# Reordering the Vector engine's per-tile work in the second attention stage, with a matching wait on the Tensor engine

A Trainium2 kernel in raw Bass, reviewed for correctness before it was run.

## The reference

~~~python
import numpy as np
import jax
import jax.numpy as jnp
def _softmax(x, axis=-1):
    return jax.nn.softmax(x, axis=axis)
def _gelu(x):
    return jax.nn.gelu(x, approximate=True)
def _silu(x):
    return jax.nn.silu(x)
def _sigmoid(x):
    return jax.nn.sigmoid(x)
def _layernorm(x, axis=-1, eps=1e-05):
    m = jnp.mean(x, axis=axis, keepdims=True)
    v = jnp.var(x, axis=axis, keepdims=True)
    return (x - m) / jnp.sqrt(v + eps)
def _scatter_add(tgt, idx, src, axis=0):
    return tgt.at[idx].add(src)
def _segment_sum(src, seg, n):
    return jax.ops.segment_sum(src, seg, n)
kernel_name = 'mk_flamingo_gated_d2_seqx_r8_effa5f'
def setup_inputs(seed: int=0):
    np.random.seed(seed)
    _w = jnp.asarray
    def _rec_inputs():
        import jax
        import jax.numpy as jnp
        _rk = jax.random.key(seed)
        x = -0.000125 + 0.9999 * jax.random.normal(jax.random.fold_in(_rk, 1), (8, 128, 256), jnp.float32)
        _lenS = 128 - jax.random.randint(jax.random.fold_in(_rk, 7), (8,), 0, max(1, 128 // 4) + 1, jnp.int32)
        _lenS2 = 128 - jax.random.randint(jax.random.fold_in(_rk, 8), (8,), 0, max(1, 128 // 4) + 1, jnp.int32)
        _ctx_2048P = jax.random.normal(jax.random.fold_in(_rk, 11), (8, 16, 256), jnp.float32)
        _ctx_2048c = jax.random.dirichlet(jax.random.fold_in(_rk, 511), 0.3 * jnp.ones((16,), jnp.float32), (8, 128))
        _ctx_2048t = jnp.einsum('bsk,bkd->bsd', _ctx_2048c, _ctx_2048P)
        _ctx_2048t = _ctx_2048t * jax.lax.rsqrt(jnp.mean(jnp.square(_ctx_2048t)) + 1e-12) * 0.953939
        ctx_2048 = -0.000514642 + 1.00011 * (_ctx_2048t + 0.3 * jax.random.normal(jax.random.fold_in(_rk, 611), (8, 128, 256), jnp.float32))
        _validS = jnp.arange(128)[None, :] < _lenS[:, None]
        _validS2 = jnp.arange(128)[None, :] < _lenS2[:, None]
        _causal = jnp.tril(jnp.ones((128, 128), dtype=bool))
        mask_BxS2_bk0 = jnp.logical_not(jnp.broadcast_to(_validS2[:, :], (8, 128)))
        mask_BxS2_ik0 = jnp.where(jnp.broadcast_to(_validS2[:, :], (8, 128)), 0, 1).astype(jnp.int32)
        _g = jax.random.normal(jax.random.fold_in(_rk, 9001), (2, 2), jnp.float32)
        _g = jnp.sign(_g) * jnp.maximum(jnp.abs(_g), 1.0) + (_g == 0) * 1.0
        g_xattn = _g[0]
        g_ffn = _g[1]
        return (x, ctx_2048, mask_BxS2_bk0, mask_BxS2_ik0, g_xattn, g_ffn)
    x, ctx_2048, mask_BxS2_bk0, mask_BxS2_ik0, g_xattn, g_ffn = _rec_inputs()
    def _L0_xattn_setup():
        import jax, jax.numpy as jnp
        import numpy as np
        key = jax.random.key(seed)
        k1, k2, k3 = jax.random.split(key, 3)
        B, S, D, M = (8, 256, 256, 128)
        hidden_states = jax.random.normal(k1, (B, S, D), dtype=jnp.float32)
        memory_tokens = jax.random.normal(k2, (B, M, D), dtype=jnp.float32)
        memory_mask = jax.random.randint(k3, (B, M), 0, 2).astype(jnp.bool_)
        return {'hidden_states': hidden_states, 'memory_tokens': memory_tokens, 'memory_mask': memory_mask}
    _L0_xattn_all = _L0_xattn_setup()
    _L0_xattn_in = {k: v for k, v in _L0_xattn_all.items() if k in ()}
    del _L0_xattn_all
    def _L0_ffn_setup():
        import jax, jax.numpy as jnp
        import numpy as np
        D_MODEL = 256
        D_FF = 1024
        GSIZE = 64
        ACT_BITS = 8
        QB = 2 ** (ACT_BITS - 1) - 1
        EPS = 1e-05
        def _ste(x, q):
            return x + jax.lax.stop_gradient(q - x)
        def _quant_weight_1b(w):
            scale = jnp.mean(jnp.abs(w))
            return _ste(w, jnp.sign(w) * scale)
        def _quant_act(x):
            shp = x.shape
            xg = x.reshape(shp[:-1] + (shp[-1] // GSIZE, GSIZE))
            s = jnp.clip(jnp.max(jnp.abs(xg), axis=-1, keepdims=True), EPS, None)
            q = jnp.round(jnp.clip(xg * (QB / s), -QB, QB)) * (s / QB)
            return _ste(x, q.reshape(shp))
        def _bitlinear(x, w):
            return _quant_act(x) @ _quant_weight_1b(w).T
        key = jax.random.key(seed)
        kx, k1, k2, k3 = jax.random.split(key, 4)
        x = jax.random.normal(kx, (4, 256, D_MODEL), dtype=jnp.float32)
        w1 = jax.random.normal(k1, (D_FF, D_MODEL), dtype=jnp.float32) * 0.02
        w2 = jax.random.normal(k2, (D_FF, D_MODEL), dtype=jnp.float32) * 0.02
        w3 = jax.random.normal(k3, (D_MODEL, D_FF), dtype=jnp.float32) * 0.02
        return {'x': x, 'w1': w1, 'w2': w2, 'w3': w3}
    _L0_ffn_all = _L0_ffn_setup()
    _L0_ffn_in = {k: v for k, v in _L0_ffn_all.items() if k in ('w1', 'w2', 'w3')}
    del _L0_ffn_all
    def _L1_xattn_setup():
        import jax, jax.numpy as jnp
        import numpy as np
        import math
        H = 256
        NH = 16
        HD = H // NH
        EPS_LN = 1e-05
        RES_SCALE_MAX = 0.3
        def _nan_clean(x, lim=10000.0):
            return jnp.nan_to_num(x, nan=0.0, posinf=lim, neginf=-lim)
        key = jax.random.key(seed)
        ks = jax.random.split(key, 12)
        B, S, T = (4, 256, 32)
        std = 1.0 / math.sqrt(H)
        return {'hidden_states': jax.random.normal(ks[0], (B, S, H), jnp.float32), 'audio_tokens': jax.random.normal(ks[1], (B, T, H), jnp.float32), 'attention_mask': jax.random.randint(ks[2], (B, T), 0, 2, jnp.int32), 'Wq': jax.random.normal(ks[3], (H, H), jnp.float32) * std, 'bq': jnp.zeros((H,), jnp.float32), 'Wk': jax.random.normal(ks[4], (H, H), jnp.float32) * std, 'bk': jnp.zeros((H,), jnp.float32), 'Wv': jax.random.normal(ks[5], (H, H), jnp.float32) * std, 'bv': jnp.zeros((H,), jnp.float32), 'Wo': jax.random.normal(ks[6], (H, H), jnp.float32) * std, 'bo': jnp.zeros((H,), jnp.float32), 'ln_gamma': jnp.ones((H,), jnp.float32), 'ln_beta': jnp.zeros((H,), jnp.float32), 'residual_scale': jnp.float32(0.05)}
    _L1_xattn_all = _L1_xattn_setup()
    _L1_xattn_in = {k: v for k, v in _L1_xattn_all.items() if k in ('Wq', 'bq', 'Wk', 'bk', 'Wv', 'bv', 'Wo', 'bo', 'ln_gamma', 'ln_beta', 'residual_scale')}
    del _L1_xattn_all
    def _L1_ffn_setup():
        import jax, jax.numpy as jnp
        import numpy as np
        DIM_IN = 256
        DIM_HIDDEN = 1024
        key = jax.random.key(seed)
        k_x, k_g, k_u, k_d = jax.random.split(key, 4)
        s_in = 1.0 / np.sqrt(DIM_IN)
        s_hid = 1.0 / np.sqrt(DIM_HIDDEN)
        x = jax.random.normal(k_x, (4, 256, DIM_IN), dtype=jnp.float32)
        w_gate = jax.random.uniform(k_g, (DIM_HIDDEN, DIM_IN), jnp.float32, -s_in, s_in)
        w_up = jax.random.uniform(k_u, (DIM_HIDDEN, DIM_IN), jnp.float32, -s_in, s_in)
        w_down = jax.random.uniform(k_d, (DIM_IN, DIM_HIDDEN), jnp.float32, -s_hid, s_hid)
        return {'x': x, 'w_gate': w_gate, 'w_up': w_up, 'w_down': w_down}
    _L1_ffn_all = _L1_ffn_setup()
    _L1_ffn_in = {k: v for k, v in _L1_ffn_all.items() if k in ('w_gate', 'w_up', 'w_down')}
    del _L1_ffn_all
    return {'x': x, 'ctx_2048': ctx_2048, 'mask_BxS2_bk0': mask_BxS2_bk0, 'mask_BxS2_ik0': mask_BxS2_ik0, 'g_xattn': g_xattn, 'g_ffn': g_ffn, 'L0_ffn_w1': _L0_ffn_in['w1'], 'L0_ffn_w2': _L0_ffn_in['w2'], 'L0_ffn_w3': _L0_ffn_in['w3'], 'L1_xattn_Wq': _L1_xattn_in['Wq'], 'L1_xattn_bq': _L1_xattn_in['bq'], 'L1_xattn_Wk': _L1_xattn_in['Wk'], 'L1_xattn_bk': _L1_xattn_in['bk'], 'L1_xattn_Wv': _L1_xattn_in['Wv'], 'L1_xattn_bv': _L1_xattn_in['bv'], 'L1_xattn_Wo': _L1_xattn_in['Wo'], 'L1_xattn_bo': _L1_xattn_in['bo'], 'L1_xattn_ln_gamma': _L1_xattn_in['ln_gamma'], 'L1_xattn_ln_beta': _L1_xattn_in['ln_beta'], 'L1_xattn_residual_scale': _L1_xattn_in['residual_scale'], 'L1_ffn_w_gate': _L1_ffn_in['w_gate'], 'L1_ffn_w_up': _L1_ffn_in['w_up'], 'L1_ffn_w_down': _L1_ffn_in['w_down']}
def reference(x, ctx_2048, mask_BxS2_bk0, mask_BxS2_ik0, g_xattn, g_ffn, L0_ffn_w1, L0_ffn_w2, L0_ffn_w3, L1_xattn_Wq, L1_xattn_bq, L1_xattn_Wk, L1_xattn_bk, L1_xattn_Wv, L1_xattn_bv, L1_xattn_Wo, L1_xattn_bo, L1_xattn_ln_gamma, L1_xattn_ln_beta, L1_xattn_residual_scale, L1_ffn_w_gate, L1_ffn_w_up, L1_ffn_w_down):
    import jax
    import jax.numpy as jnp
    def _L0_xattn_ref(hidden_states, memory_tokens, memory_mask):
        import jax, jax.numpy as jnp
        import numpy as np
        B, S, D = hidden_states.shape
        scale = 1.0 / jnp.sqrt(jnp.asarray(D, hidden_states.dtype))
        scores = jnp.einsum('bsd,bmd->bsm', hidden_states, memory_tokens) * scale
        neg_inf = jnp.asarray(-1e+30, scores.dtype)
        scores = jnp.where(memory_mask[:, None, :], scores, neg_inf)
        attn = jax.nn.softmax(scores, axis=-1)
        readout = jnp.einsum('bsm,bmd->bsd', attn, memory_tokens)
        valid_b = jnp.any(memory_mask, axis=-1)
        out = jnp.where(valid_b[:, None, None], readout, jnp.zeros_like(readout))
        return out
    def _L0_ffn_ref(x, w1, w2, w3):
        import jax, jax.numpy as jnp
        import numpy as np
        D_MODEL = 256
        D_FF = 1024
        GSIZE = 64
        ACT_BITS = 8
        QB = 2 ** (ACT_BITS - 1) - 1
        EPS = 1e-05
        def _ste(x, q):
            return x + jax.lax.stop_gradient(q - x)
        def _quant_weight_1b(w):
            scale = jnp.mean(jnp.abs(w))
            return _ste(w, jnp.sign(w) * scale)
        def _quant_act(x):
            shp = x.shape
            xg = x.reshape(shp[:-1] + (shp[-1] // GSIZE, GSIZE))
            s = jnp.clip(jnp.max(jnp.abs(xg), axis=-1, keepdims=True), EPS, None)
            q = jnp.round(jnp.clip(xg * (QB / s), -QB, QB)) * (s / QB)
            return _ste(x, q.reshape(shp))
        def _bitlinear(x, w):
            return _quant_act(x) @ _quant_weight_1b(w).T
        h = jax.nn.silu(_bitlinear(x, w1)) * _bitlinear(x, w2)
        return _bitlinear(h, w3)
    def _L1_xattn_ref(hidden_states, audio_tokens, attention_mask, Wq, bq, Wk, bk, Wv, bv, Wo, bo, ln_gamma, ln_beta, residual_scale):
        import jax, jax.numpy as jnp
        import numpy as np
        import math
        H = 256
        NH = 16
        HD = H // NH
        EPS_LN = 1e-05
        RES_SCALE_MAX = 0.3
        def _nan_clean(x, lim=10000.0):
            return jnp.nan_to_num(x, nan=0.0, posinf=lim, neginf=-lim)
        B, S, _ = hidden_states.shape
        T = audio_tokens.shape[1]
        hs = _nan_clean(hidden_states).astype(jnp.float32)
        at = _nan_clean(audio_tokens).astype(jnp.float32)
        def proj(x, W, b, L):
            y = x @ W.T + b
            return y.reshape(B, L, NH, HD).transpose(0, 2, 1, 3)
        q = _nan_clean(proj(hs, Wq, bq, S))
        k = _nan_clean(proj(at, Wk, bk, T))
        v = _nan_clean(proj(at, Wv, bv, T))
        scale = max(math.sqrt(HD), 1e-08)
        scores = jnp.einsum('bhsd,bhtd->bhst', q, k) / scale
        scores = jnp.clip(scores, -50.0, 50.0)
        scores = jnp.nan_to_num(scores, nan=0.0, posinf=50.0, neginf=-50.0)
        attend = (attention_mask.astype(jnp.float32) > 0.5)[:, None, None, :]
        scores = jnp.where(attend, scores, -10000.0)
        scores = jnp.clip(scores, -50.0, 50.0)
        probs = jax.nn.softmax(scores, axis=-1)
        probs = jnp.nan_to_num(probs, nan=0.0, posinf=1.0, neginf=0.0)
        probs = probs / (probs.sum(axis=-1, keepdims=True) + 1e-08)
        ctx = jnp.einsum('bhst,bhtd->bhsd', probs, v)
        ctx = ctx.transpose(0, 2, 1, 3).reshape(B, S, H)
        delta = _nan_clean(ctx @ Wo.T + bo)
        rs = jnp.clip(residual_scale, 0.0, RES_SCALE_MAX)
        delta = rs * delta
        mu = delta.mean(axis=-1, keepdims=True)
        var = jnp.mean((delta - mu) ** 2, axis=-1, keepdims=True)
        delta = (delta - mu) / jnp.sqrt(var + EPS_LN) * ln_gamma + ln_beta
        return delta
    def _L1_ffn_ref(x, w_gate, w_up, w_down):
        import jax, jax.numpy as jnp
        import numpy as np
        DIM_IN = 256
        DIM_HIDDEN = 1024
        gate = jnp.einsum('bsd,hd->bsh', x, w_gate)
        up = jnp.einsum('bsd,hd->bsh', x, w_up)
        gated = jax.nn.silu(gate) * up
        return jnp.einsum('bsh,dh->bsd', gated, w_down)
    x = x + jnp.tanh(g_xattn[0]) * _L0_xattn_ref(_layernorm(x, axis=-1), ctx_2048, mask_BxS2_bk0)
    x = x + jnp.tanh(g_ffn[0]) * _L0_ffn_ref(_layernorm(x, axis=-1), L0_ffn_w1, L0_ffn_w2, L0_ffn_w3)
    x = x + jnp.tanh(g_xattn[1]) * _L1_xattn_ref(_layernorm(x, axis=-1), ctx_2048, mask_BxS2_ik0, L1_xattn_Wq, L1_xattn_bq, L1_xattn_Wk, L1_xattn_bk, L1_xattn_Wv, L1_xattn_bv, L1_xattn_Wo, L1_xattn_bo, L1_xattn_ln_gamma, L1_xattn_ln_beta, L1_xattn_residual_scale)
    x = x + jnp.tanh(g_ffn[1]) * _L1_ffn_ref(_layernorm(x, axis=-1), L1_ffn_w_gate, L1_ffn_w_up, L1_ffn_w_down)
    return x
_drawn_inputs = setup_inputs
def setup_inputs(seed=0):
    import zlib
    import numpy as np
    out = dict(_drawn_inputs(seed))
    spreads = {'g_ffn': (-1.0, 0.6),
     'L1_xattn_bq': (0.0, 0.279),
     'L1_xattn_bk': (0.0, 0.8),
     'L1_xattn_bv': (0.0, 0.1),
     'L1_xattn_bo': (0.0, 0.1),
     'L1_xattn_ln_gamma': (1.0, 0.2),
     'L1_xattn_ln_beta': (0.0, 0.1)}
    factors = {'L0_ffn_w1': 5.587, 'L0_ffn_w2': 5.087, 'L0_ffn_w3': 5.126}
    for name, (base, spread) in spreads.items():
        noise = np.random.default_rng([zlib.crc32(name.encode()), seed]).standard_normal(out[name].shape)
        drawn = base * np.exp(spread * noise) if base else spread * noise
        out[name] = jnp.asarray(drawn.astype(out[name].dtype))
    for name, factor in factors.items():
        out[name] = (out[name] * factor).astype(out[name].dtype)
    return out
~~~

## The kernel before

This version passed the check below.

Parts that the change does not touch are left out, as marked.

~~~python
import math
from contextlib import ExitStack
import concourse.bass as bass
from concourse import mybir
P = 128
NT = 8
D = 256
DC = D // P
FF = 1024
FC = FF // P
HALF = FF // 2
GS = 64
NH = 16
HD = D // NH
HB32 = 32
CT4 = P // HB32
HPC = P // HD
TG = 512
NG = NT * P // TG
TPG = TG // P
QB = 127.0
Q_EPS = 1e-5
LN_EPS = 1e-5
NEG = 1e30
MAGIC = 1.5 * 2.0 ** 23
CLIP = 50.0
EXP_HI = math.exp(CLIP)
EXP_LO = math.exp(-CLIP)
RES_MAX = 0.3
# ... lines 30 to 33 left out
ALU = mybir.AluOpType
ACT = mybir.ActivationFunctionType
AX = mybir.AxisListType
# ... lines 37 to 41 left out
def pipeline(eng, step, lag=1, lead=1, first=None):
    first = lag + 1 if first is None else first
    pairs = (NT - lead - first) // 2
    for t in range(first):
# ... lines 46 to 51 left out
def gated_block(nc, x, ctx, ctx_t, mask_b, mask_i, scalars, w0_in, w3_0, wqkvo, bq, bk, bv, bo,
                gamma, beta, w1_in, wd_1, ident_in, heads_in, out):
    with ExitStack() as stack:
        def sb(name, shape, dt=F32):
            return stack.enter_context(nc.sbuf_tensor(name, shape, dt))
        def sem(name):
            return stack.enter_context(nc.semaphore(name))
        X = sb("X", [P, NT, D])
        CTX = sb("CTX", [P, NT, D])
        CTXT = sb("CTXT", [P, DC, NT * P])
        MASK8 = sb("MASK8", [P, NT, P], U8)
        MASKS = sb("MASKS", [P, 2, NT, P])
        MASKF = MASKS[:, 0, :, :]
        MASKB = MASKS[:, 1, :, :]
        MASKI = sb("MASKI", [P, NT], I32)
        SC_HI = sb("SC_HI", [P, NT])
        GATES = sb("GATES", [P, 5])
        TANHG = sb("TANHG", [P, 4])
        VG = sb("VG", [P, NT])
        ident = sb("ident", [P, P])
        HM = sb("HM", [P, HPC])
        ONES = sb("ONES", [P, P])
        WARM = sb("WARM", [P, 1])
        MHALF = sb("MHALF", [P, 1])
        WRAW = sb("WRAW", [P, 3, DC * FF])
        SGN = sb("SGN", [P, 3, DC * FF], F32R)
        ABSP = sb("ABSP", [P, 3 * NT])
        ABSS = sb("ABSS", [P, 3])
        WSC = sb("WSC", [P, 3])
        WHI = sb("WHI", [P, 3, DC * FF], F32R)
        WLO = sb("WLO", [P, 3, DC * FF], F32R)
        WQK = sb("WQK", [P, 4, DC, D])
        BQ = sb("BQ", [P, DC])
        BK = sb("BK", [P, DC])
        BV = sb("BV", [P, D])
        BO = sb("BO", [P, D])
        GAM = sb("GAM", [P, D])
        BET = sb("BET", [P, D])
        RES = sb("RES", [P, 1])
        ST = sb("ST", [P, 2, 6])
        MV = sb("MV", [P, 2, 2])
        STA = sb("STA", [P, NT, 6])
        MVA = sb("MVA", [P, NT, 2])
        EPSV = sb("EPSV", [P, 2])
        MVS = sb("MVS", [P, NT, 2])
        RSTD = sb("RSTD", [P, NT])
# ... lines 98 to 101 left out
        CARRY = sb("CARRY", [P, 2])
        XH = sb("XH", [P, 2, D])
        HT = sb("HT", [P, 2, DC, P])
        SM = sb("SM", [P, 2, P])
        NMX = sb("NMX", [P, 2])
        EX = sb("EX", [P, 2, P])
        SUM = sb("SUM", [P, 2])
        RC = sb("RC", [P, 1])
        RR = sb("RR", [P, 1])
        ET = sb("ET", [P, 2, P])
        XSD = sb("XSD", [P, 2, 4])
        XR = sb("XR", [P, 4])
        XV = sb("XV", [P, D])
        XQ = sb("XQ", [P, 2, D])
        XQH = sb("XQH", [P, 2, DC, P], F32R)
        XQL = sb("XQL", [P, 2, DC, P], F32R)
        SIL = sb("SIL", [P, 2, HALF])
        HBQ = sb("HBQ", [P, 4, FF])
        HB = HBQ[:, 0:2, :]
        HSD = sb("HSD", [P, 2, FF // GS])
        HR = sb("HR", [P, 2, FF // GS])
        HQ = HBQ[:, 2:4, :]
        HQH = sb("HQH", [P, FC, P], F32R)
        HQL = sb("HQL", [P, FC, P], F32R)
        CT = sb("CT", [P, 2, DC, P])
        KT = sb("KT", [P, 2, DC, P])
        V1 = sb("V1", [P, 2, NH, HB32])
        ONE2 = sb("ONE2", [P, 2, HB32])
        KTA = MASKS[:].rearrange("p a t n -> p (a t n)").rearrange("p (t c n) -> p t c n", t=NT,
                                                                    c=DC)
        VA = CTX
        QT = sb("QT", [P, DC, P])
        QM = [WRAW[:, p, :].rearrange("p (c h n) -> p c h n", c=DC, h=HPC) for p in range(2)]
        PR = HBQ[:].rearrange("p (b a) n -> p b (a n)", b=2)
        RD = sb("RD", [P, D])
        OT = sb("OT", [P, D])
        DL = sb("DL", [P, D])
        XD = sb("XD", [P, D])
        D2 = sb("D2", [P, D])
        HTH = SGN[:, 0, :].rearrange("p (c n) -> p c n", c=DC)
        HTL = SGN[:, 1, :].rearrange("p (c n) -> p c n", c=DC)
        GUH = SGN[:, 2, 0:2 * TG].rearrange("p (b n) -> p b n", b=2)
        GUL = SGN[:, 2, 2 * TG:4 * TG].rearrange("p (b n) -> p b n", b=2)
        SG = WRAW[:, 2, 0:2 * TG].rearrange("p (b n) -> p b n", b=2)
        GU = WRAW[:, 2, 2 * TG:4 * TG].rearrange("p (b n) -> p b n", b=2)
        PB = [stack.enter_context(nc.psum_tensor(f"PB{i}", [P, 512], F32)) for i in range(8)]
# ... lines 148 to 155 left out
        def flat(W):
            return W[:].rearrange("p m n -> p (m n)")
        def q_heads(eng, ops, t, p, c, done):
            eng.wait_ge(c_qe, 2 * t + 2)
            need(eng, c_s, 4 * (t - 1))
            ops.tensor_tensor(QM[p][:, c, :, :],
# ... lines 162 to 180 left out
        (b_xd, b_xq, b_xh, b_xl, b_gu, b_sil, b_h, b_am, b_sd, b_r, b_v, b_w, b_hq, b_ht, b_hh,
         b_hl, b_y) = (sem("b_" + n) for n in ("xd", "xq", "xh", "xl", "gu", "sil", "h", "am",
                                               "sd", "r", "v", "w", "hq", "ht", "hh", "hl", "y"))
        (c_ct, c_kv, c_kt, c_va, c_kp, c_v, c_ht, c_q, c_qe, c_qd, c_qp, c_s, c_ex, c_p, c_dn, c_pv, c_rd,
         c_o, c_dl, c_de, c_st, c_mv, c_ve, c_r2, c_d2, c_xb) = (
            sem("c_" + n) for n in ("ct", "kv", "kt", "va", "kp", "v", "ht", "q", "qe", "qd", "qp", "s",
# ... lines 187 to 221 left out
        def _(pool):
# ... lines 223 to 293 left out
            def step_c(t, p):
                if live(t + 1):
                    q_heads(pool, nc.gpsimd, t + 1, 1 - p, 1, c_qp)
                    v_tile(t + 1, 1 - p)
                if live(t):
# ... lines 299 to 308 left out
            pool.wait_ge(w_lo, NT)
            q_heads(pool, nc.gpsimd, 0, 0, 1, c_qp)
            pool.wait_ge(set_c, 1)
            pool.wait_ge(set_pool, 8)
# ... lines 313 to 318 left out
        def _(dve):
# ... lines 320 to 332 left out
            def stats(t, p, m):
                stats_sum(t, p, m)
                stats_mean(p, m)
                stats_eps(t, p, m)
            def norm(t, p, stage):
                n = t + stage * NT
                need(dve, xt_done, n - 1)
                if stage == 0:
                    dve.wait_ge(rstd_ready, 1 if isinstance(t, int) and t < NT // 2 else 2)
                else:
                    dve.wait_ge(rstd_ready, n - NT + 3)
                nc.vector.tensor_scalar(XH[:, p, :], X[:, t, :], MVS[:, bass.ds(t, 1), 0],
                                        RSTD[:, bass.ds(t, 1)], ALU.subtract, ALU.mult
                                        ).then_inc(ln_done, 1)
            for half in range(2):
# ... lines 348 to 357 left out
                nc.vector.tensor_tensor(MVS[:, th, :], MVA[:, th, :],
                                        EPSV[:].unsqueeze(1).broadcast_to([P, NT // 2, 2]),
                                        ALU.add).then_inc(ve_ready, 1)
            norm(0, 0, 0)
            norm(1, 1, 0)
            dve.wait_ge(ld["mask"], 16)
            nc.vector.tensor_copy(MASKF, MASK8[:]).then_inc(set_dve, 1)
# ... lines 365 to 372 left out
            def step_a(t, p):
# ... lines 374 to 394 left out
                if live(t + 2):
                    norm(t + 2, p, 0)
                if live(t - 1):
                    dve.wait_ge(a_rc, 2 * t)
# ... lines 399 to 410 left out
            def quant_x(t, p):
                norm(t, p, 1)
                xg = XH[:, p, :].rearrange("p (g s) -> p g s", s=GS)
                xv = XV[:].rearrange("p (g s) -> p g s", s=GS)
# ... lines 415 to 426 left out
                dve.wait_ge(b_xd, 5 * t + 4)
                nc.vector.tensor_scalar(XV[:], XV[:], MAGIC, -MAGIC, ALU.add, ALU.add
                                        ).then_inc(b_xd, 1)
                dve.wait_ge(b_xd, 5 * t + 5)
                nc.vector.tensor_tensor(XQ[:, p, :].rearrange("p (g s) -> p g s", s=GS), xv,
                                        XSD[:, p, :].unsqueeze(2).broadcast_to(bc), ALU.mult
                                        ).then_inc(b_xq, 1)
            quant_x(0, 0)
            step_a(NT, 0)
            step_a(NT + 1, 1)
            def lo_x(t, p):
                dve.wait_ge(b_xh, t + 1)
                nc.vector.tensor_tensor(XQL[:, p, :, :].rearrange("p c n -> p (c n)"),
                                        PB[4][:, 0:D],
                                        XQH[:, p, :, :].rearrange("p c n -> p (c n)").bitcast(F32),
                                        ALU.subtract).then_inc(b_xl, 1)
            def hidden(t, p, half):
                h = HB[:, p, half * HALF:(half + 1) * HALF]
                gs = slice(half * HALF // GS, (half + 1) * HALF // GS)
                n = 2 * t + half
                dve.wait_ge(b_sil, n + 1)
                need(dve, b_hq, n - 3)
                nc.vector.scalar_tensor_tensor(
                    out=h, in0=PB[2 * half + 1][:], scalar=WSC[:, 1:2],
                    in1=SIL[:, half, :], op0=ALU.mult, op1=ALU.mult).then_inc(b_h, 1)
                dve.wait_ge(b_h, n + 1)
                nc.vector.tensor_reduce(HSD[:, p, gs], h.rearrange("p (g s) -> p g s", s=GS),
                                        AX.X, ALU.max, apply_absolute_value=True
                                        ).then_inc(b_am, 1)
                dve.wait_ge(b_am, n + 1)
                nc.vector.tensor_scalar(HSD[:, p, gs], HSD[:, p, gs], Q_EPS, 1.0 / QB,
                                        ALU.max, ALU.mult).then_inc(b_sd, 1)
                dve.wait_ge(b_sd, n + 1)
                nc.vector.reciprocal(HR[:, p, gs], HSD[:, p, gs]).then_inc(b_r, 1)
            def update_b(u, p):
                dve.wait_ge(b_y, 2 * u + 2)
                nc.vector.scalar_tensor_tensor(
                    out=X[:, u, :], in0=PB[7][:, 0:D], scalar=WSC[:, 2:3], in1=X[:, u, :],
                    op0=ALU.mult, op1=ALU.add).then_inc(x_done, 1)
            def lo_h(u, k):
                dve.wait_ge(b_hh, 2 * u + k + 1)
                js = slice(4 * k, 4 * k + 4)
                nc.vector.tensor_tensor(HQL[:, js, :].rearrange("p c n -> p (c n)"), PB[5 + k][:],
                                        HQH[:, js, :].rearrange("p c n -> p (c n)").bitcast(F32),
                                        ALU.subtract).then_inc(b_hl, 1)
            def step_b(t, p):
                if live(t + 1):
                    quant_x(t + 1, 1 - p)
                if live(t):
                    hidden(t, p, 0)
                if live(t - 1):
                    lo_h(t - 1, 0)
                if live(t - 2):
                    update_b(t - 2, p)
                if live(t):
                    hidden(t, p, 1)
                if live(t + 1):
                    lo_x(t + 1, 1 - p)
                if live(t - 2):
                    stats(t - 2, p, t - 2 + NT)
                if live(t - 1):
                    lo_h(t - 1, 1)
            dve.wait_ge(w_abs, NT)
            nc.vector.tensor_reduce(ABSS[:], ABSP[:].rearrange("p (m n) -> p m n", m=3), AX.X, ALU.add).then_inc(wsum, 1)
            dve.wait_ge(wsum, 2)
            nc.vector.tensor_scalar(WSC[:], PB[0][:, 0:3], 1.0 / (D * FF), None, ALU.mult
                                    ).then_inc(wsc, 1)
            dve.wait_ge(wsc, 1)
            nc.vector.tensor_scalar(WSC[:, 2:3], WSC[:, 2:3], TANHG[:, 2:3], None, ALU.mult
                                    ).then_inc(wsc, 1)
            lo_x(0, 0)
            dve.wait_ge(ld["bias"], 16 * 8)
            n0 = 3
            nc.vector.tensor_scalar(SC_HI[:], MASKI[:], 0.5, None, ALU.is_gt).then_inc(set_dve, 1)
            nc.vector.tensor_scalar(RES[:], GATES[:, 4:5], 0.0, RES_MAX, ALU.max, ALU.min
                                    ).then_inc(set_dve, 1)
            dve.wait_ge(set_dve, n0 + 2)
            nc.vector.tensor_scalar(SC_HI[:], SC_HI[:], EXP_HI, EXP_LO, ALU.mult, ALU.max
                                    ).then_inc(set_dve, 1)
            nc.vector.tensor_scalar(BO[:], BO[:], RES[:], None, ALU.mult).then_inc(set_dve, 1)
            nc.vector.tensor_scalar(GAM[:], GAM[:], TANHG[:, 1:2], None, ALU.mult
                                    ).then_inc(set_dve, 1)
            nc.vector.tensor_scalar(BET[:], BET[:], TANHG[:, 1:2], None, ALU.mult
                                    ).then_inc(set_c, 1)
            dve.wait_ge(set_dve, n0 + 5)
            dve.wait_ge(wsc, 2)
            pipeline(dve, step_b, lag=0, first=3)
            norm(0, 0, 2)
            norm(1, 1, 2)
            lo_h(NT - 1, 0)
            update_b(NT - 2, 0)
            dve.wait_ge(w_lo, NT)
            q_heads(dve, nc.vector, 0, 0, 0, c_qd)
            lo_h(NT - 1, 1)
            stats(NT - 2, 0, 2 * NT - 2)
            update_b(NT - 1, 1)
            stats(NT - 1, 1, 2 * NT - 1)
            def norm_d(u):
                need(dve, d_t, u)
                dve.wait_ge(rstd_ready, u + 2 * NT + 3)
                nc.vector.tensor_scalar(XD[:], X[:, u, :], MVS[:, bass.ds(u, 1), 0],
                                        RSTD[:, bass.ds(u, 1)], ALU.subtract, ALU.mult
                                        ).then_inc(d_ln, 1)
            def lo_d(u):
                dve.wait_ge(d_hh, u + 1)
                nc.vector.tensor_tensor(HTL[:, :, bass.ds(u * P, P)],
                                        PB[4][:, 0:D].rearrange("p (c n) -> p c n", c=DC),
                                        HTH[:, :, bass.ds(u * P, P)].bitcast(F32), ALU.subtract
                                        ).then_inc(d_hl, 1)
            def step_c(t, p):
                if live(t):
                    dve.wait_ge(c_ex, 4 * t + 4)
                    nc.vector.tensor_scalar(PR[:, p, :], PR[:, p, :], SC_HI[:, bass.ds(t, 1)],
                                            EXP_LO, ALU.min, ALU.max).then_inc(c_p, 1)
                if live(t + 1):
                    q_heads(dve, nc.vector, t + 1, 1 - p, 0, c_qd)
                if live(t - 2):
                    norm_d(t - 2)
                if live(t - 1):
                    dve.wait_ge(c_dn, t)
                    nc.vector.reciprocal(RD[:], PB[7][:, 0:D]).then_inc(c_rd, 1)
                if live(t + 2):
                    norm(t + 2, p, 2)
                if live(t - 1):
                    dve.wait_ge(c_rd, t)
                    dve.wait_ge(c_pv, t)
                    need(dve, c_dl, t - 1)
                    nc.vector.tensor_tensor(OT[:], PB[6][:, 0:D], RD[:], ALU.mult
                                            ).then_inc(c_o, 1)
                    dve.wait_ge(c_dl, t)
                    nc.vector.scalar_tensor_tensor(
                        out=DL[:], in0=PB[5][:, 0:D], scalar=RES[:], in1=BO[:],
                        op0=ALU.mult, op1=ALU.add).then_inc(c_de, 1)
                    bn_wait(c_de, t, 0)
                    nc.vector.bn_stats(ST2[:], DL[:]).then_inc(c_st, 1)
                    bn_wait(c_st, t, 1)
                    nc.vector.bn_aggr(MV2[:], ST2[:]).then_inc(c_mv, 1)
                    dve.wait_ge(c_mv, t)
                    nc.vector.tensor_scalar(VE2[:], MV2[:, 1:2], LN_EPS, None, ALU.add
                                            ).then_inc(c_ve, 1)
                if live(t - 2):
                    lo_d(t - 2)
                if live(t - 1):
                    nc.vector.scalar_tensor_tensor(
                        out=D2[:], in0=DL[:], scalar=MV2[:, 0:1], in1=GAM[:],
                        op0=ALU.subtract, op1=ALU.mult).then_inc(c_d2, 1)
                    dve.wait_ge(c_d2, t)
                    dve.wait_ge(c_r2, t)
                    dve.wait_ge(c_xb, t)
                    nc.vector.scalar_tensor_tensor(
                        out=X[:, t - 1, :], in0=D2[:], scalar=RSTD2[:], in1=X[:, t - 1, :],
                        op0=ALU.mult, op1=ALU.add).then_inc(x_done, 1)
                    stats(t - 1, 1 - p, t - 1 + 2 * NT)
            pipeline(dve, step_c, lag=2, lead=2, first=2)
            with dve.Fori(0, NG) as g:
                for j in range(FC):
                    n = FC * g + j
                    b = j % 2
                    dve.wait_ge(d_sil, n + 1)
                    nc.vector.tensor_tensor(GU[:, b, :], SG[:, b, :], PB[2 * b + 1][:], ALU.mult
                                            ).then_inc(d_g, 1)
                    dve.wait_ge(d_gh, n + 1)
                    if j >= 2:
                        dve.wait_ge(d_dn, n - 1)
                    nc.vector.tensor_tensor(GUL[:, b, :], GU[:, b, :],
                                            GUH[:, b, :].bitcast(F32), ALU.subtract
                                            ).then_inc(d_gl, 1)
                dve.wait_ge(d_dn, FC * g + FC)
                for k in range(TPG):
                    t = TPG * g + k
                    nc.vector.scalar_tensor_tensor(
                        out=X[:, t, :], in0=PB[6 + k // 2][:, (k % 2) * D:(k % 2 + 1) * D],
                        scalar=TANHG[:, 3:4], in1=X[:, t, :], op0=ALU.mult, op1=ALU.add
                        ).then_inc(x_done, 1)
        @block.scalar
        def _(act):
            act.dma_start(ident[:], ident_in).then_inc(ld["ident"], 16)
            act.dma_start(MASK8[:], mask_b.partition_broadcast(P)).then_inc(ld["mask"], 16)
            act.dma_start(GATES[:], scalars.partition_broadcast(P)).then_inc(ld["small"], 16)
            act.wait_ge(ld["small"], 16)
            nc.scalar.activation(TANHG[:], GATES[:, 0:4], ACT.Tanh).then_inc(set_act, 1)
            def warm(func):
                nc.scalar.activation(WARM[:], TANHG[:, 0:1], func).then_inc(set_act, 1)
                warm.count += 1
                act.wait_ge(set_act, warm.count)
            warm.count = 1
            def copy_ht(t, p, bank, ready, used, done, base=0):
                act.wait_ge(ready, t + base + 1)
                need(act, used, t - 1)
                nc.scalar.copy(HT[:, p, :, :].rearrange("p c n -> p (c n)"), PB[bank][:, 0:D]
                               ).then_inc(done, 1)
            def sign_slice(t):
                s = bass.ds(t * 3 * D, 3 * D)
                nc.scalar.activation(flat(SGN)[:, s], flat(WRAW)[:, s], ACT.Sign
                                     ).then_inc(w_sgn, 1)
                for k in range(3):
                    s = bass.ds(t * 3 * D + k * D, D)
                    mm = nc.scalar.activation(flat(WHI)[:, s], flat(WRAW)[:, s],
                                              ACT.Abs, accum_out=ABSP[:, bass.ds(3 * t + k, 1)])
                mm.then_inc(w_abs, 1)
            def step_a(t, p):
                if live(t):
                    act.wait_ge(a_mx, t + 1)
                    need(act, a_te, t - 1)
                    need(act, a_rc, 2 * t - 2)
                    nc.scalar.activation(EX[:, p, :], SM[:, p, :], ACT.Exp,
                                         bias=NMX[:, p:p + 1], accum_out=SUM[:, p:p + 1]
                                         ).then_inc(a_ex, 1)
                if live(t + 2):
                    copy_ht(t + 2, p, p, xt_done, a_sc, a_ht)
                if live(t):
                    act.wait_ge(a_te, t + 1)
                    need(act, a_ro, t - 1)
                    nc.scalar.copy(ET[:, p, :], PB[4 + p][:, 0:P]).then_inc(a_et, 1)
                if isinstance(t, int) and t == 1:
                    act.wait_ge(ld["w0"], 16)
                if isinstance(t, int) and t == 2:
                    act.wait_ge(ld["w3"], 16)
                if live(t - 1):
                    sign_slice(t - 1)
            copy_ht(0, 0, 0, xt_done, a_sc, a_ht)
            copy_ht(1, 1, 1, xt_done, a_sc, a_ht)
            pipeline(act, step_a, lag=1, lead=2, first=3)
            def hi_x(t, p):
                act.wait_ge(xt_done, t + NT + 1)
                need(act, b_gu, 2 * (t - 1))
                nc.scalar.copy(XQH[:, p, :, :].rearrange("p c n -> p (c n)"), PB[4][:, 0:D]
                               ).then_inc(b_xh, 1)
            def kv_out(t):
                act.wait_ge(c_kv, t + 1)
                for c in range(DC):
                    nc.scalar.activation(KTA[:, bass.ds(t, 1), c, :],
                                         PB[5][:, c * P:(c + 1) * P].unsqueeze(1),
                                         ACT.Identity, bias=BK[:, c:c + 1]).then_inc(c_kt, 1)
                nc.scalar.copy(VA[:, bass.ds(t, 1), :], PB[5][:, D:2 * D].unsqueeze(1)
                               ).then_inc(c_va, 1)
            def hi_slice(t):
                if isinstance(t, int) and t == 0:
                    act.wait_ge(ld["w1"], 16)
                    act.wait_ge(ld["wd"], 16)
# ... lines 667 to 672 left out
            def q_out(t):
                act.wait_ge(c_q, t + 1)
                need(act, c_qd, t)
                need(act, c_qp, t)
                for c in range(DC):
                    nc.scalar.activation(QT[:, c, :], PB[4][:, D + c * P:D + (c + 1) * P],
                                         ACT.Identity, bias=BQ[:, c:c + 1]).then_inc(c_qe, 1)
            def silu(t, half):
                act.wait_ge(b_gu, 2 * t + half + 1)
# ... lines 682 to 760 left out
        def _(pe):
# ... lines 762 to 825 left out
                if isinstance(u, int) and u == 0:
                    pe.wait_ge(x_done, NT)
                pe.wait_ge(b_hq, 2 * u + k + 1)
                need(pe, b_hl, 2 * u - 1 + k)
                if k == 0:
                    pe.wait_ge(c_va, u + 1)
                for j in range(4):
                    at = (4 * k + j) * P
                    mm = nc.tensor.transpose(PB[5 + k][:, j * P:(j + 1) * P],
                                             HQ[:, p, at:at + P], ident[:])
                mm.then_inc(b_ht, 1)
            def kv(t, p):
                pe.wait_ge(c_ct, t + 1)
                need(pe, b_hl, 2 * t - 1)
                for hc in range(DC):
                    for c in range(DC):
                        nc.tensor.matmul(PB[5][:, hc * P:(hc + 1) * P],
                                         WQK[:, 1, c, hc * P:(hc + 1) * P], CT[:, p, c, :],
                                         start=(c == 0), stop=(c == DC - 1))
                for c in range(DC):
                    mm = nc.tensor.matmul(PB[5][:, D:2 * D], CT[:, p, c, :], WQK[:, 2, c, :],
                                          start=(c == 0), stop=(c == DC - 1))
                mm.then_inc(c_kv, 1)
            def step_b(t, p):
                if live(t):
                    pe.wait_ge(b_xl, t + 1)
                    gate_up(t, p, 0)
                if live(t - 1):
                    transpose_hq(t - 1, 1 - p, 0)
                if live(t - 2):
                    down_b(t - 2, 1)
                if live(t):
                    gate_up(t, p, 1)
                if live(t + 1):
                    transpose_xq(t + 1, 1 - p)
                if live(t - 1):
                    transpose_hq(t - 1, 1 - p, 1)
                if live(t):
                    kv(t, p)
                if live(t - 1):
                    down_b(t - 1, 0)
            pe.wait_ge(a_et, NT)
            transpose_xq(0, 0)
            pe.wait_ge(wsum, 1)
            nc.tensor.matmul(PB[0][:, 0:3], ONES[:], ABSS[:], start=True, stop=True
                             ).then_inc(wsum, 1)
            pe.wait_ge(w_sgn, NT)
            pe.wait_ge(wsc, 1)
            pe.wait_ge(a_mk, NT)
            pe.wait_ge(ld["qk"], 16)
            pipeline(pe, step_b, lag=0, first=3)
            def xt_c(t, p):
                pe.wait_ge(ln_done, t + 1 + 2 * NT)
                need(pe, c_qe, 2 * t)
                transpose_x(XH[:, p, :], 4, xt_done)
            def q(t, p):
                pe.wait_ge(c_ht, t + 1)
                need(pe, c_d2, t - 2)
                for hc in range(DC):
                    for c in range(DC):
                        mm = nc.tensor.matmul(PB[4][:, D + hc * P:D + (hc + 1) * P],
                                              WQK[:, 0, c, hc * P:(hc + 1) * P], HT[:, p, c, :],
                                              start=(c == 0), stop=(c == DC - 1))
                mm.then_inc(c_q, 1)
            def heads(bank, parts, p):
                for c in range(DC):
                    for e in range(2):
                        for j in range(CT4):
                            h = HPC * c + 2 * j + e
                            mm = nc.tensor.matmul(
                                PB[bank][HB32 * j:HB32 * (j + 1), c * P:(c + 1) * P],
                                parts(h), PR[:, p, h * P:(h + 1) * P],
                                start=(e == 0), stop=(e == 1))
                return mm
            def scores(t, p):
                pe.wait_ge(c_qd, t + 1)
                pe.wait_ge(c_qp, t + 1)
                pe.wait_ge(c_kp, t + 1)
                for b in range(4):
                    need(pe, c_ex, 4 * t - 3 + b)
                    h0 = 4 * b % HPC
                    nc.tensor.matmul(PB[b][:], KT[:, p, 4 * b // HPC, :],
                                     QM[p][:, 4 * b // HPC, h0:h0 + 4, :],
                                     start=True, stop=True).then_inc(c_s, 1)
            def step_c(t, p):
                if live(t) and not (isinstance(t, int) and t == 0):
                    scores(t, p)
                if live(t + 1):
                    q(t + 1, 1 - p)
                if live(t - 1):
                    pe.wait_ge(c_p, t)
                    need(pe, c_rd, t - 1)
                    heads(7, lambda h: ONE2[:, h % 2, :], 1 - p).then_inc(c_dn, 1)
                    pe.wait_ge(c_v, 2 * t)
                    need(pe, c_o, t - 1)
                    heads(6, lambda h: V1[:, 1 - p, h, :], 1 - p).then_inc(c_pv, 1)
                if live(t + 2):
                    xt_c(t + 2, p)
                if live(t - 1):
                    pe.wait_ge(c_o, t)
                    need(pe, c_de, t - 1)
                    for c in range(DC):
                        mm = nc.tensor.matmul(PB[5][:, 0:D], OT[:, c * P:(c + 1) * P],
                                              WQK[:, 3, c, :], start=(c == 0),
                                              stop=(c == DC - 1))
                    mm.then_inc(c_dl, 1)
                if live(t - 2):
                    pe.wait_ge(d_ln, t - 1)
                    if live(t + 2):
                        pe.wait_ge(c_ht, t + 3)
                    transpose_x(XD[:], 4, d_t)
            pe.wait_ge(b_xl, NT)
            xt_c(0, 0)
            transpose_hq(NT - 1, 1, 0)
            q(0, 0)
            down_b(NT - 2, 1)
            transpose_hq(NT - 1, 1, 1)
            down_b(NT - 1, 0)
            xt_c(1, 1)
            pe.wait_ge(b_h, 2 * NT)
            scores(0, 0)
            down_b(NT - 1, 1)
            pe.wait_ge(b_hl, 2 * NT)
            pe.wait_ge(x_done, 2 * NT)
            pipeline(pe, step_c, lag=2, lead=2, first=2)
            pe.wait_ge(c_ex, 4 * NT)
            pe.wait_ge(w_lo, NT)
            def down(j, g):
                n = FC * g + j
                b = j % 2
                pe.wait_ge(d_gl, n + 1)
                if j == 0:
                    pe.wait_ge(x_done, TPG * g + 3 * NT)
                for k in range(TPG):
                    ts = slice(k * P, (k + 1) * P)
                    terms = ((GUH, WHI), (GUH, WLO), (GUL, WHI))
                    for i, (act_part, w_part) in enumerate(terms):
                        mm = nc.tensor.matmul(
                            PB[6 + k // 2][:, (k % 2) * D:(k % 2 + 1) * D],
                            act_part[:, b, ts], wdown(w_part, j),
                            start=(j == 0 and i == 0 and k % 2 == 0),
                            stop=(j == FC - 1 and i == 2), skip_group_check=True)
                mm.then_inc(d_dn, 1)
            with pe.Fori(0, NG) as g:
                pe.wait_ge(d_hl, TPG * g + TPG)
                for j in range(FC):
                    n = FC * g + j
                    b = j % 2
                    if j >= 2:
                        pe.wait_ge(d_g, n - 1)
                    for m in range(2):
                        terms = ((HTH, WHI), (HTL, WHI), (HTH, WLO))
                        for c in range(DC):
                            for i, (act_part, w_part) in enumerate(terms):
                                mm = nc.tensor.matmul(
                                    PB[2 * b + m][:], wcol(w_part, m, c, j),
                                    act_part[:, c, bass.ds(g * TG, TG)],
                                    start=(c == 0 and i == 0), stop=(c == DC - 1 and i == 2))
                    mm.then_inc(d_gu, 1)
                    if j >= 1:
                        down(j - 1, g)
                down(FC - 1, g)
def kernel(**inputs):
    import numpy as np
    import concourse.bacc as bacc
    from concourse.bass_utils import run_bass_kernel_spmd
    arrays = layout(np, inputs)
    nc = bacc.Bacc("TRN2", target_bir_lowering=False, num_devices=1)
    args = [nc.dram_tensor(n, a.shape, mybir.dt.from_np(a.dtype), kind="ExternalInput").ap()
            for n, a in arrays.items()]
    out = nc.dram_tensor("out_dram", (NT, P, D), F32, kind="ExternalOutput").ap()
    gated_block(nc, *args, out)
    r = run_bass_kernel_spmd(nc, [arrays], core_ids=[0])
    return r.results[0]["out_dram"]
def layout(np, inputs):
    a = {k: np.asarray(v) for k, v in inputs.items()}
    def up(w):
        return w.T.reshape(DC, P, w.shape[0])
    def down(w):
        return w.T.reshape(FC, P, D)
    ready = {
        "x_dram": a["x"],
        "ctx_dram": a["ctx_2048"],
        "ctxt_dram": a["ctx_2048"].reshape(NT * P, D).T.reshape(DC, P, NT * P),
        "mask_b_dram": a["mask_BxS2_bk0"],
        "mask_i_dram": a["mask_BxS2_ik0"].T,
        "scalars_dram": np.concatenate([a["g_xattn"], a["g_ffn"],
                                        a["L1_xattn_residual_scale"].reshape(1)]),
        "w0_dram": np.stack([up(a["L0_ffn_w1"]), up(a["L0_ffn_w2"])]),
        "w3_dram": down(a["L0_ffn_w3"]),
        "wqkvo_dram": np.stack([a["L1_xattn_W" + n].T.reshape(DC, P, D) for n in "qkvo"]),
        "bq_dram": a["L1_xattn_bq"].reshape(DC, P).T,
        "bk_dram": a["L1_xattn_bk"].reshape(DC, P).T,
        "bv_dram": a["L1_xattn_bv"],
        "bo_dram": a["L1_xattn_bo"],
        "gamma_dram": a["L1_xattn_ln_gamma"],
        "beta_dram": a["L1_xattn_ln_beta"],
        "w1_dram": np.stack([up(a["L1_ffn_w_gate"]), up(a["L1_ffn_w_up"])]),
        "wd_dram": down(a["L1_ffn_w_down"]),
        "ident_dram": np.eye(P, dtype=np.float32),
        "heads_dram": (np.arange(P)[:, None] // HD == np.arange(HPC)).astype(np.float32),
    }
    return {k: np.ascontiguousarray(v) for k, v in ready.items()}
~~~

## The change

In the second cross-attention pipeline, `step_c` on the Vector engine now issues the two normalisations (`norm(t + 2, p, 2)` and `norm_d(t - 2)`) first, so their results are ready early for the Tensor engine's transposes. The clip, the reciprocal and the `OT` product follow directly, and the head-masked query copy moves behind `OT` so that the output projection can start sooner. Because `d_ln` no longer follows the Vector engine's own wait for the query evacuation, the Tensor engine's last transposes of `XD` wait on `c_qe` themselves. The arithmetic is unchanged.

~~~diff
--- before.py
+++ after.py
@@ -533,27 +533,27 @@
                                         PB[4][:, 0:D].rearrange("p (c n) -> p c n", c=DC),
                                         HTH[:, :, bass.ds(u * P, P)].bitcast(F32), ALU.subtract
                                         ).then_inc(d_hl, 1)
             def step_c(t, p):
+                if live(t + 2):
+                    norm(t + 2, p, 2)
+                if live(t - 2):
+                    norm_d(t - 2)
                 if live(t):
                     dve.wait_ge(c_ex, 4 * t + 4)
                     nc.vector.tensor_scalar(PR[:, p, :], PR[:, p, :], SC_HI[:, bass.ds(t, 1)],
                                             EXP_LO, ALU.min, ALU.max).then_inc(c_p, 1)
-                if live(t + 1):
-                    q_heads(dve, nc.vector, t + 1, 1 - p, 0, c_qd)
-                if live(t - 2):
-                    norm_d(t - 2)
                 if live(t - 1):
                     dve.wait_ge(c_dn, t)
                     nc.vector.reciprocal(RD[:], PB[7][:, 0:D]).then_inc(c_rd, 1)
-                if live(t + 2):
-                    norm(t + 2, p, 2)
-                if live(t - 1):
                     dve.wait_ge(c_rd, t)
                     dve.wait_ge(c_pv, t)
                     need(dve, c_dl, t - 1)
                     nc.vector.tensor_tensor(OT[:], PB[6][:, 0:D], RD[:], ALU.mult
                                             ).then_inc(c_o, 1)
+                if live(t + 1):
+                    q_heads(dve, nc.vector, t + 1, 1 - p, 0, c_qd)
+                if live(t - 1):
                     dve.wait_ge(c_dl, t)
                     nc.vector.scalar_tensor_tensor(
                         out=DL[:], in0=PB[5][:, 0:D], scalar=RES[:], in1=BO[:],
                         op0=ALU.mult, op1=ALU.add).then_inc(c_de, 1)
@@ -932,8 +932,10 @@
                 if live(t - 2):
                     pe.wait_ge(d_ln, t - 1)
                     if live(t + 2):
                         pe.wait_ge(c_ht, t + 3)
+                    else:
+                        pe.wait_ge(c_qe, 2 * NT)
                     transpose_x(XD[:], 4, d_t)
             pe.wait_ge(b_xl, NT)
             xt_c(0, 0)
             transpose_hq(NT - 1, 1, 0)
~~~

## The check

The check is the build for the chip, then a run in the instruction-level simulator with its race detector on. The run must end, and the outputs must be finite and agree with the reference within bounds. The ways it can end:

A. it passes
B. a data race: two accesses to the same memory (SBUF, PSUM or DRAM) that nothing orders, a PSUM bank conflict among them
C. a semaphore race: a wait that different increments can meet, or an increment or clear that is not ordered with a wait and can change what the wait sees
D. deadlock or hang: instructions wait on each other for ever, whether the build finds the cycle, the simulator stops, or the run times out
E. NaN or inf turns up in an output or on the way
F. wrong values: finite, but they differ from the reference by more than the check allows
G. a read of memory that was never written or still holds another tile's data, or an access out of bounds
H. the build refuses the kernel: no space, an operand or instruction that the hardware rules do not allow, or a check of the builder such as low-precision accumulation
I. the chip stops the program with an error

## The review, before the run

`pipeline(..., lag=2, lead=2, first=2)` gives pairs = (8-2-2)//2 = 2. Taking its hidden body as prologue, pairs and epilogue, steps 0–1 are static, 2–5 looped and 6–9 static. Parts of the Scalar and Pool streams are not shown, so their order is deduced from waits that the earlier version had to satisfy.

**PB4, the riskiest buffer.** Columns 0:D hold the transposes of `XH` and `XD`, and columns D:2D hold q. Per the Trainium skill's PSUM page, two engines in one bank and quadrant collide even at disjoint columns, so every pair of accesses needs order.
- `transpose_x(XD[:], 4, d_t)` against the Scalar engine's `q_out(t+1)`. Before, `d_ln` came after `q_heads(t+1)`, which waits for `c_qe` 2t+4. That implication is gone.
  - For t ≤ 5, `c_ht` t+3 means `copy_ht(t+2)`, which needs `xt_c(t+2)`, which has `need(pe, c_qe, 2 * t)`, here 2t+4. It is closed explicitly.
  - For t = 6, `q(7)` is the last q and `q_out(7)` brings `c_qe` to 16. The new `pe.wait_ge(c_qe, 2 * NT)` waits for exactly that, and the total is 8 × 2 = 16, so it can be met.
- `xt_c(t+2)` and `XD(t-2)` against the Vector engine's read in `lo_d(t-3)`. That read is in step t-1, followed by `dve.wait_ge(c_d2, t)`. Both `ln_done` and `d_ln` of step t still come after it.
- `q(t+1)` against `lo_d(t-3)`: `need(pe, c_d2, t - 2)` evaluates to t-1, and that D2 is issued after `lo_d(t-3)`. Unchanged.

**Early `norm(t+2)`.** It overwrites `XH[p]`. `need(dve, xt_done, n - 1)` is t+17, the count after `xt_c(t)`, the last reader of that half. For t = 0 and 1 those are the `xt_c(0,0)` and `xt_c(1,1)` of the prologue. The wait on `rstd_ready` is t+13, from the preceding stage. Moving this read of `X[:, t+2]` earlier can only help a later writer.

**Early `norm_d(t-2)`.** It now comes after `stats(t-2)`, with only `norm(t+2)` between where that is live. The wait `u + 2 * NT + 3` = t+17 covers this tile's statistics, so MVS, RSTD and X are settled. XD reuse is held by `need(dve, d_t, u)`.

**Deadlock.** `norm_d(t-2)` now blocks before `c_p` t+1 and `c_qd` t+2 are given, so the RSTD producer must not need either.
- `c_p` t+1 feeds `heads` for tile t, in Tensor step t+1. `c_qd` t+2 feeds `scores(t+1)`, also step t+1, and `q_out(t+2)`, whose q is in step t+1. That step follows the `XD(t-2)` transpose, which already needed this `norm_d`. The old order would have hung too.
- `exp(t)` and `q_out(t+1)` may precede the producer. They need `scores(t)` and `q(t+1)`, which use `c_qd` t+1, `c_ht` t+2 and `c_d2` t-1, all supplied by earlier steps.
- `heads(t-1)` needs `c_p` t, `c_rd` t-1 and `c_o` t-1, all from Vector step t-1. `c_dn` t and `c_pv` t therefore arrive without the moved `q_heads`.
- `q_heads(t+1)` after OT waits for `c_qe` 2t+4. `q_out(t+1)` needs `c_qd` only at t+1, from the previous step.

**Other buffers.**
- RD to OT: `dve.wait_ge(c_rd, t)` is still there, now back to back.
- OT reuse: `need(dve, c_dl, t - 1)`.
- PB7 and PB6 reuse: `need(pe, c_rd, t - 1)` and `need(pe, c_o, t - 1)`, both explicit.
- QM reuse: `need(eng, c_s, 4 * (t - 1))`, which is 4t for tile t+1. QT reuse: `need(act, c_qd, t)` and `need(act, c_qp, t)`.
- PR: clip still waits for all four exponentials; the Tensor engine waits for `c_p`.
- Counts: no increment is added, removed or given to another engine. Each moved call keeps its `live` guard, so `c_qd`, `ln_done`, `d_ln` and `c_p` reach the same totals.

**Numerics, shapes and build.** Operands and operations are the same. The only new instruction is a constant wait in static steps.

The least trusted place is the unseen producer of `rstd_ready` and its position in the Scalar or Pool step; the argument above covers it only indirectly.

A 0.89, B 0.04, C 0.01, D 0.04, E 0.002, F 0.01, G 0.003, H 0.003, I 0.002

Forecast: A

## The result

The version passed the check.

## An earlier try

An earlier version of this change failed with a data race:

~~~text
PsumBankConflict: PSUM bank conflict (core 0): PE WRITE(PB4) and the earlier Activation READ(PB4) both use PSUM bank 4, partitions 0-31, and nothing orders them: the earlier instruction is Activation instruction #229 and engine PE is only synchronized with Activation instructions through #227. Two engines may not access one 2048-byte PSUM bank within the same 32-partition quadrant at the same time, reads included and whether or not their bytes overlap (here partitions 0-127 on Activation and 0-127 on PE): the bank is one single-ported RAM per partition and the hardware does not arbitrate. On trn2 the NEFF runs to completion and NRT reports TRAINIUM_NC_ERROR_TYPE_PSUM_COLLISION (NRT_EXEC_COMPLETED_WITH_ERR, code 1004), a colliding read can return corrupted data and a colliding Activation or DVE write is mostly dropped; measured for every pairing of a PE write, an Activation read or write and a DVE read or write in one block, clean across quadrants and across banks. Order the two with a semaphore wait, or put them on different banks. (neuron-cc's scheduler fences such pairs, in a pass concourse does not run; Tile serializes the accesses to each PSUM bank.)
[cut]
~~~

From that version to this one:

~~~diff
--- before.py
+++ after.py
@@ -927,18 +927,20 @@
                     for c in range(DC):
                         mm = nc.tensor.matmul(PB[5][:, 0:D], OT[:, c * P:(c + 1) * P],
                                               WQK[:, 3, c, :], start=(c == 0),
                                               stop=(c == DC - 1))
                     mm.then_inc(c_dl, 1)
                 if live(t - 2):
                     pe.wait_ge(d_ln, t - 1)
                     if live(t + 2):
                         pe.wait_ge(c_ht, t + 3)
+                    else:
+                        pe.wait_ge(c_qe, 2 * NT)
                     transpose_x(XD[:], 4, d_t)
             pe.wait_ge(b_xl, NT)
             xt_c(0, 0)
             transpose_hq(NT - 1, 1, 0)
             q(0, 0)
             down_b(NT - 2, 1)
             transpose_hq(NT - 1, 1, 1)
             down_b(NT - 1, 0)
             xt_c(1, 1)
~~~

## Which parts matter

Each of these was run through the same check:

- the change without its part at lines 537 to 537 (from `if live(t):`) of the kernel before: deadlocked ("DeadlockException: Deadlock detected! / simulate(): machine quiescent with 7 timeline(s) still parked — deadlock: /   core 0 I-1258: parked on SemWait { wait: SyncWait { sync_type: semaphore, id: 172, ant_name: Some("c_ex"), wait_mode: sem_ge_imm, wait_value: Some(8), wait_reg: None }, receive_overhead_ns: 7 }")
- the change without its part at lines 541 to 544 (from `if live(t + 1):`) of the kernel before: failed with a data race ("RaceCondition: Single-core race (core 0) / WRITE(WRAW) without proper synchronization with prior op WRITE(WRAW) which is DVE instruction #325, but this WRITE is only synchronized with DVE instructions through #321. / Prior Instruction I-1259 : DVE TensorTensor wait:S[c_qe]>=4 out=[dt.float32@WRAW_set+2048:[[6144, 128], [1, 1024]]] in=[dt.float32@QT_set:[[256, 128], [0, 8], [1, 128]], dt.float32@HM_set:[[8, 128], [1, 8], [0, 128]]] op=AluOpType.mult  update:S[c_qd]++1")
- the change without its part at lines 936 to 936 (from `transpose_x(XD[:], 4, d_t)`) of the kernel before: failed with a data race ("PsumBankConflict: PSUM bank conflict (core 0): PE WRITE(PB4) and the earlier Activation READ(PB4) both use PSUM bank 4, partitions 0-31, and nothing orders them: the earlier instruction is Activation instruction #229 and engine PE is only synchronized with Activation instructions through #227. Two engines may not access one 2048-byte PSUM bank within the same 32-partition quadrant at the same time, reads included and whether or not their bytes overlap (here partitions 0-127 on Activation and 0-127 on PE): the bank is one single-ported RAM per partition a")

## Why

**PB4 in the last steps.** This is the place that decided the outcome, and the earlier try shows it. Bank 4 takes the Tensor engine's transposes in columns 0:D and q in columns D:2D. The Scalar engine reads q there in `q_out`, which posts `c_qe` twice per tile.

Before the change, `norm_d(t - 2)` stood after `q_heads(dve, nc.vector, t + 1, ...)`. That helper begins with `eng.wait_ge(c_qe, 2 * t + 2)`, evaluated for tile t+1. So `d_ln` also told the Tensor engine that `q_out(t+1)` was over. With `norm_d` at the top of the step, `d_ln` no longer says that.

For t ≤ 5 a line on the Tensor engine still says it. `xt_c(t + 2, p)` comes earlier in the same step, and its `need(pe, c_qe, 2 * t)` evaluates to 2t+4. From t = 6 there is no `xt_c`, and the `c_ht` wait is skipped. The first such step transposes `XD` for tile 4 while `q_out(7)` may still be reading.

`pe.wait_ge(c_qe, 2 * NT)` closes this. It waits for 16, the second increment of `q_out(7)` and the full total of 8 × 2.

The earlier try lacked only that wait and failed with "PE WRITE(PB4) and the earlier Activation READ(PB4) both use PSUM bank 4 ... and nothing orders them". The run without the part at line 936 gives the same message. The report names no tile. That it is `q_out(7)` follows from the code, and from a wait on `c_qe` at 16 being the whole cure.

**Both halves of each move.** The run without the part at line 537 drops the new `norm` and `norm_d` calls while the old ones stay deleted. The report names no engine; by the code the waiter is Vector step 1, at `dve.wait_ge(c_ex, 4 * t + 4)`, value 8. That value needs the exponentials of tile 1, and those need `scores(1)` in Tensor step 1. By the code, the Tensor engine is held earlier, in step 0, where `xt_c(2)` needs `ln_done` at 2+1+16 = 19. Only 8+8+2 = 18 increments exist, because `norm(2)` is nowhere. The printed report shows only the `c_ex` waiter.

The run without the part at lines 541 to 544 keeps the old `q_heads` and `norm_d` beside the new ones. The prior write waits on `c_qe` ≥ 4 and starts 2048 elements into WRAW. That is tile 1, `QM[1]`, c = 0. The doubled call writes the same region again in Vector step 0, and nothing makes the second write wait for the first.

**Early `norm(t+2)`.** `need(dve, xt_done, n - 1)`, here t+17, covers `xt_c(t)`, the last reader of that half of XH. It is not the sole guard: `q_heads(t)`, one step before on the Vector engine, waits for `c_qe` 2t+2, and `q_out(t)` comes after `q(t)`, which the Tensor engine issues after `xt_c(t)`.

**Early `norm_d(t-2)`.** `u + 2 * NT + 3` is t+17 on `rstd_ready`, and `need(dve, d_t, u)` guards XD.

**`q_heads` after OT.** It waits for `c_qe` 2t+4. `q_out(t+1)` needs `c_qd` and `c_qp` only at t+1, and the Vector engine gave that `c_qd` one step before. `c_dn` and `c_pv` for tile t-1 need `c_p` t, also from the step before. The reciprocal and OT therefore do not depend on the moved call.

**What is not settled.** Neither the line 537 run nor the lines 541 to 544 run tests an order: one loses calls, the other doubles them. Moving only `norm` or only `norm_d` was not run. The producer of `rstd_ready` is left out above, so its place cannot be read here; the pass shows that it does not deadlock with the new order. No time is shown, so any gain is open.

## On a chip

No chip run and no timing is shown, so the pass leaves the speed of the new order and agreement on silicon open. The bank-4 rule the new wait satisfies is a chip rule too: the Trainium skill's page "PSUM — Partial Sum Buffer" says the hardware does not arbitrate such collisions and that colliding reads mostly get wrong data.

## The review in hindsight

The forecast was right, and the step that decided it was the first one: "Before, `d_ln` came after `q_heads(t+1)`, which waits for `c_qe` 2t+4. That implication is gone." It then split the steps at t = 6, found the `xt_c` wait that covers t ≤ 5, and checked that 2 × NT = 16 can be met. The earlier try and the line 936 run fail at that bank, for want of that wait.

Its remark that the moved calls keep the totals of `ln_done` fits the line 537 run. With the `norm` and `norm_d` calls dropped, `ln_done` stops at 18 by the code, and the machine deadlocks with a wait for `c_ex` at 8. No run tests its `xt_done` count for `norm(t+2)`.

One small roundabout: for t ≤ 5 the review reaches `c_qe` through `c_ht` and `copy_ht`. The shorter proof is that `xt_c(t + 2, p)` stands earlier in the same Tensor step and itself waits for `c_qe`. The conclusion is the same.

## What to carry to other kernels

When a call is moved earlier on one engine, list every wait it used to stand behind. Its semaphore passed those on to other engines for free. For each one that a consumer relied on, find another wait that still gives the order, or add one on the consumer. Check the last steps of a pipeline separately, because a guard such as `live(t + 2)` can drop the wait that covers the steady state. For PSUM, look for such lost order by bank and quadrant, since disjoint columns do not help.
